# A change to a kernel

A Trainium2 kernel in raw Bass. Each change is traced through the code before it is run; then its result is given, and at the end why.

## The inputs

From the reference program:

~~~python
kernel_name = 'mk_adaln_d1_jaxref_r8_7fcaa9'
~~~

The reference program's inputs, by name, type and shape:

~~~text
L0_attn_x: float32 [8, 256, 256]
L0_attn_W_qkv: float32 [8192, 256]
L0_attn_W_z: float32 [4096, 256]
L0_attn_W_b: float32 [32, 256]
L0_attn_W_a: float32 [32, 256]
L0_attn_conv_w: float32 [8192, 4]
L0_attn_dt_bias: float32 [32]
L0_attn_A_log: float32 [32]
L0_attn_norm_w: float32 [128]
L0_attn_W_out: float32 [256, 4096]
L0_ffn_w_gate: float32 [256, 1024]
L0_ffn_w_up: float32 [256, 1024]
L0_ffn_w_down: float32 [1024, 256]
L0_c: float32 [8, 256]
L0_wmod: float32 [256, 1536]
~~~

## The kernel

This version passes the check below. Parts that the changes do not touch are left out, as marked.

~~~python
from collections import namedtuple
from contextlib import ExitStack
import concourse.bass as bass
from concourse import mybir
ALU = mybir.AluOpType
ACT = mybir.ActivationFunctionType
AXX = mybir.AxisListType.X
F32 = mybir.dt.float32
F16 = mybir.dt.float16
P = 128
HP = P // 2
B, T, C = 8, 256, 256
NK, PV = 16, 2
NV = NK * PV
TAPS = 4
FF = 1024
CK = C // P
BG = 2
NB = B // BG
CH = T // P
TL = BG * CH
TOK = BG * T
U = TL * PV
NT = B * CH
STEPS = NK * NB
LOOP = 2 * NB
LEVELS = (2, 4, 8, 16, 32, 64)
NL = len(LEVELS)
YL = NL - 1
PLANES = 4
UNITS = NT
HEADROOM = TL + 1
EPS_LN, EPS_RMS, EPS_K2 = 1e-5, 1e-6, 1e-24
KQ_SCALE = 16.0
# ... lines 35 to 41 stand in the diff
COLS_READY = 4
QCOLS, ZCOL, OCOL, WCOLS = 512, 1024, 1536, 2048
Step = namedtuple("Step", "hp i")
def adaln_deltanet_ffn(nc, x, wh, nw, wba, dtb, alog, wgate, wup, wdown, cT, wmod, out):
    with ExitStack() as ctx:
        def sb(name, shape, dt=F32):
            return ctx.enter_context(nc.sbuf_tensor(name, shape, dt))
        S = {}
        def sig(name):
            if name not in S:
                S[name] = ctx.enter_context(nc.semaphore(name))
            return S[name]
        def need(eng, name, count):
            if count <= 0:
                return
            eng.wait_ge(sig(name), count)
        bank = [ctx.enter_context(nc.psum_tensor(f"bank{i}", [P, 512], F32)) for i in range(8)]
        bP, bB, bS, bL = bank[0:2], bank[2:4], bank[4:6], bank[6:8]
        ident = sb("ident", [P, P])
        ident16 = sb("ident16", [P, P], F16)
        twoI = sb("twoI", [P, P])
        le = sb("le", [P, P])
        ones = sb("ones", [P, P])
# ... lines 65 to 71 left out
        cols = sb("cols", [P, KINDS, NT, NV])
# ... lines 73 to 76 left out
        cc = sb("cc", [P, 4, TOK])
        n2 = sb("n2", [P, 4, 2, TL])
        n2m = sb("n2m", [P, 4, 2, TL])
        sq = sb("sq", [P, 2, TL, P])
# ... lines 81 to 87 left out
        moving = sb("moving", [P, 2, U, P], F16)
        standing = sb("standing", [P, 2, U, P], F16)
# ... lines 90 to 98 left out
        inv = sb("inv", [P, 2, U, P], F16)
        invT = sb("invT", [P, 2, U, P], F16)
        yl = sb("yl", [P, NL, U, P], F16)
# ... lines 102 to 108 left out
        osc = sb("osc", [P, 2, TL, PV])
# ... lines 110 to 121 left out
        ba_exp, ba_neg, ba_one, ba_dt = (sol[:, i].rearrange("p (t h) -> p t h", h=NV) for i in range(2, 6))
# ... lines 123 to 125 left out
        def wmod_cols(kk, i):
            if kk == 0:
                return setup_pt[:, i * C:i * C + C]
            return setup_pt[:, (6 + i) * C:(7 + i) * C] if i < 2 else wmod_late[:, (i - 2) * C:(i - 1) * C]
# ... lines 130 to 136 left out
        silu_c = f_small[:, 0:CK * B].rearrange("p (k b) -> p k b", k=CK)
# ... lines 138 to 141 left out
        gate_raw, g_abs = (flat(tt[0:B])[:, i * 2 * C:i * 2 * C + 2 * C].rearrange("p (h c) -> p h c", h=2) for i in range(2))
        gate_rows, g_sign = (flat(go[0:B])[:, i * 2 * C:i * 2 * C + 2 * C].rearrange("p (h c) -> p h c", h=2) for i in range(2))
# ... lines 144 to 147 left out
        rank_parts = inv[:].rearrange("p r u s -> p (r u s)").rearrange("p (b k s) -> p b k s", b=NB, k=RANK)
        rank_store = nc.dram_tensor("rank_store", (P, NB, RANK, P), F16, kind="Internal").ap()
        def rank_rows(r, side):
            return (moving, standing)[side][HP:HP + 2 * RANK, r].rearrange("p u s -> p (u s)")
        gate_store = nc.dram_tensor("gate_store", (B, 2 * C), F32, kind="Internal").ap()
# ... lines 153 to 178 left out
        def N(s):
            return s.hp * LOOP + s.i
# ... lines 181 to 221 left out
        def grid(bk):
            return bk[:].rearrange("p (u s) -> p u s", s=P)
        block = ctx.enter_context(nc.Block())
        @block.sync
        def _(sp):
            sp.dma_start(cT_sb, cT).then_inc(sig("x_dma_0"), 16)
            sp.dma_start(x_in[0], x_t[0]).then_inc(sig("x_dma_0"), 16)
            sp.dma_start(setup_pt[:, 0:2 * C], wmod[:, 0, 0:2 * C]).then_inc(sig("cond_dma"), 16)
            sp.dma_start(setup_pt[:, 6 * C:8 * C], wmod[:, 1, 0:2 * C]).then_inc(sig("cond_dma"), 16)
# ... lines 231 to 239 left out
            sp.dma_start(setup_pt[:, 2 * C:6 * C], wmod[:, 0, 2 * C:]).then_inc(sig("setup_dma"), 16)
            sp.dma_start(wmod_late, wmod[:, 1, 2 * C:]).then_inc(sig("setup_dma"), 16)
            def load_weights(head, count):
                need(sp, "w_lo", count * 4)
                need(sp, "wc", count)
# ... lines 245 to 251 stand in the diff
                need(sp, "e_ps", (n - 1) * 2)
                hp_, b_ = n // NB, n % NB
                src = rank_store[8 * hp_:8 * hp_ + 8, b_].rearrange("u k s -> k u s")
                for side in range(2):
# ... lines 256 to 272 stand in the diff
                rows_ = gate_store[4 * half:4 * half + 4, kind * C:kind * C + C]
                return sp.dma_start(dst[:, 4 * half:4 * half + 4], rows_.unsqueeze(0).broadcast_to([P, 4, C]))
# ... lines 275 to 304 left out
        def _(pool):
            gp = nc.gpsimd
            cst = sig("pool_const")
# ... lines 308 to 336 left out
            def rank_masks_upper(r):
                gp.affine_select(out=moving[0:HP, r], in_=moving[0:HP, r], compare_op=ALU.is_ge, fill=0.0, base=1,
                                 pattern=[[0, U], [-1, P]], channel_multiplier=2).then_inc(cst, 1)
# ... lines 340 to 343 left out
            def layernorm_rstd(b):
                ts = slice(b * TL, b * TL + TL)
                pool.wait_ge(sig("ln_aggr"), (b + 1) * TL)
                gp.tensor_tensor(ve[:, ts], mv[:, ts, 1], eps[:, 0:TL], ALU.add).then_inc(sig("ln_eps"), 1)
                pool.wait_ge(sig("ln_eps"), b + 1)
                gp.tensor_tensor(rstd[:, ts], ve[:, ts], mhalf[:, 0:TL], ALU.pow).then_inc(sig("ln_rstd"), 1)
            for b in range(NB):
                layernorm_rstd(b)
                if b == 0:
                    gp.tensor_copy(same[:, 0, :], ident16[:]).then_inc(sig("same_ends"), 1)
                    gp.tensor_copy(same[:, 7, :], ones[:]).then_inc(sig("same_ends"), 1)
# ... lines 355 to 366 stand in the diff
            for r in range(2):
# ... lines 368 to 375 left out
            def split_weights(s):
                if head(s) + 1 >= NK:
                    return
                q, to = blk(s), 1 - par(s)
                need(pool, "w_hi", (head(s) + 1) * 8 + 2 * q + 2)
                qs_ = slice(q * 512, q * 512 + 512)
                gp.tensor_tensor(w16[:, to, 1, qs_], w_raw[:, qs_], w16[:, to, 0, qs_], ALU.subtract).then_inc(sig("w_lo"), 1)
            def queries_low(s):
                n = N(s)
                need(pool, "qh", n + 1)
                need(pool, "kq_ps", n)
                need(pool, "kx_ps", n)
                gp.tensor_tensor(q16[:, 1].rearrange("p t s -> p (t s)"), cc[:, 1],
                                 q16[:, 0].rearrange("p t s -> p (t s)"), ALU.subtract).then_inc(sig("ql"), 1)
            def scaled_low(s):
                n = N(s)
                need(pool, "ush", n + 1)
# ... lines 393 to 406 stand in the diff
                                 ALU.mult).then_inc(sig("b_le"), 1)
            def decay_beta(s):
                n = N(s)
                need(pool, "ex", n * 2 + 2)
                need(pool, "pt", n)
                need(pool, "at", n)
                need(pool, "b_le", n + 1)
                gp.tensor_tensor(e_b[:, :, 1:P + 1], e_raw, b_le[:], ALU.mult).then_inc(sig("eb"), 1)
# ... lines 415 to 427 left out
            def output_scale(s):
# ... lines 429 to 432 left out
                gp.tensor_tensor(osc[:, 0], oss[:], n2m[:, blk(s), 1].unsqueeze(2).broadcast_to([P, TL, PV]),
                                 ALU.add).then_inc(sig("osc"), 1)
                need(pool, "osc", n * 2 + 1)
                need(pool, "go", n)
                gp.tensor_tensor(osc[:, 1].rearrange("p t v -> p (t v)"), osc[:, 0].rearrange("p t v -> p (t v)"),
                                 mhalf[:, 0:U], ALU.pow).then_inc(sig("osc"), 1)
            def scaled_output(s):
                n = N(s)
                need(pool, "osc", n * 2 + 2)
# ... lines 442 to 448 stand in the diff
            def unit_system(s):
# ... lines 450 to 452 left out
                gp.affine_select(out=a1[:, ring(s)], in_=at, compare_op=ALU.not_equal, fill=1.0, base=0,
                                 pattern=[[0, U], [1, P]], channel_multiplier=-1).then_inc(sig("a1"), 1)
            def first_inverse(s):
                n = N(s)
                need(pool, "a1", n + 1)
                need(pool, "tm_ps", (n - 1) * 2)
                gp.tensor_tensor(invT[:, ring(s)], maskT1[:].unsqueeze(1).broadcast_to([P, U, P]), a1[:, ring(s)],
                                 ALU.mult).then_inc(sig("it"), 1)
# ... lines 461 to 464 left out
            def hidden_rstd(j):
                pool.wait_ge(sig("ln_aggr"), NT + j + 1)
# ... lines 467 to 469 left out
                pool.wait_ge(sig("ln_eps"), NB + j + 1)
                gp.tensor_tensor(f_rstd[:, r_], f_ve[:, r_], mhalf[:, 0:1], ALU.pow).then_inc(sig("ln_rstd"), 1)
            def hidden_low(j):
                b, ts = j // TL, slice(j % TL * P, j % TL * P + P)
                pool.wait_ge(sig("f_hi"), j + 1)
                gp.tensor_tensor(h16[:, 1, :, b, ts], h_f[:, j % 4], h16[:, 0, :, b, ts], ALU.subtract).then_inc(sig("f_lo"), 1)
# ... lines 476 to 482 stand in the diff
                    unit_system(s1)
                    first_inverse(s1)
# ... lines 485 to 490 left out
                if s0:
                    queries_low(s0)
                if s3:
# ... lines 494 to 504 stand in the diff
                if s2:
# ... lines 506 to 534 left out
        def _(pe):
            mm = nc.tensor.matmul
            def m(o_, l_, r_, start=True, stop=True):
                return mm(o_, l_, r_, start=start, stop=stop, skip_group_check=True)
            def tr(o_, i_, id_):
                return nc.tensor.transpose(o_, i_, id_)
            def modulation_columns(dst, kinds):
                for k in range(CK):
                    for i_, i in enumerate(kinds):
                        for kk in range(CK):
                            ins = m(dst[:, (k * 2 + i_) * B:(k * 2 + i_ + 1) * B], wmod_cols(kk, i)[:, k * P:k * P + P],
                                    silu_c[:, kk, :], start=(kk == 0), stop=(kk == CK - 1))
                ins.then_inc(sig("modT_ps"), 1)
# ... lines 548 to 570 left out
            m(bank[7][:, 256:256 + 2 * NV], ones[0:1, :], rows).then_inc(sig("rows_ps"), 1)
            pe.wait_ge(sig("rows_upper"), NL)
            for i in range(NL):
                ins = m(bank[6 + i // 4][:, P * (i % 4):P * (i % 4) + P], blockrows[:, i, :], blockrows[:, i, :])
            ins.then_inc(sig("same_ps"), 1)
            gate_products(0)
            turn_input(2)
            turn_input(3)
# ... lines 579 to 592 stand in the diff
                pe.wait_ge(sig("g_log"), 3 + 2 * NB)
                pe.wait_ge(sig("pool_const"), CONSTS - 6)
                pe.wait_ge(sig("ba_done"), 2)
                for i in range(2):
                    for b in range(NB):
                        ins = m(bank[4 + i][:, b * P:b * P + P], sol[:, 1 + i, b * P:b * P + P], le[:])
                    ins.then_inc(sig("cum_ps"), 1)
# ... lines 600 to 605 stand in the diff
                m(bank[7][:], gt[:], gl).then_inc(sig("cum_ps"), 1)
            even_ident = ident16[:].rearrange("p (b h) -> p b h", h=2)[:, :, 0]
# ... lines 608 to 612 left out
            def project(i, s):
                if i == 0:
                    need(pe, "w_lo", (head(s) + 1) * 4 if head(s) else 2)
                    if head(s) == 0:
                        pe.wait_ge(sig("h_split"), blk(s) + 1)
                split_product(bP[i % 2][:],
                              [[weights(s, a, c * QCOLS + i * P, c * QCOLS + i * P + P) for a in range(2)] for c in range(CK)],
                              [[h16[:, a, c, blk(s), :] for a in range(2)] for c in range(CK)]).then_inc(sig("proj_ps"), 1)
            def decay_product(h, s):
                n = N(s)
                need(pe, f"rank_in_{n % 2}", (n // 2 + 1) * 32)
                K_ = HP + 2 * RANK
                for u in range(4 * h, 4 * h + 4):
                    ins = m(bP[h][:, (u % 4) * P:(u % 4) * P + P], standing[0:K_, n % 2, u], moving[0:K_, n % 2, u])
                ins.then_inc(sig("e_ps"), 1)
# ... lines 628 to 640 left out
            def project_output(h, s):
                need(pe, "gw", N(s) * 2 + h + 1)
                for t in range(2 * h, 2 * h + 2):
                    ins = split_product(bP[h][:, (t % 2) * C:(t % 2) * C + C],
                                        [[goT16[:, a, t * PV + p_] for a in range(2)] for p_ in range(PV)],
                                        [[weights(s, a, OCOL + p_ * C, OCOL + p_ * C + C) for a in range(2)] for p_ in range(PV)])
# ... lines 647 to 661 stand in the diff
                for t in range(TL):
                    ins = tr(bB[1][:, t * P:t * P + P], kn[:, ring(s), t], ident[:])
                ins.then_inc(sig("knt_ps"), 1)
# ... lines 665 to 668 left out
            def key_key(s):
                need(pe, "kh", N(s) + 1)
                need(pe, "kl", N(s) + 1)
                for t in range(TL):
                    ins = key_pairs(bB[0][:, t * P:t * P + P], s, t, k16, t)
                ins.then_inc(sig("kk_ps"), 1)
            def key_query(s):
                need(pe, "kl", N(s) + 1)
                need(pe, "ql", N(s) + 1)
                for t in range(TL):
                    ins = key_pairs(bB[1][:, t * P:t * P + P], s, t, q16, t)
                ins.then_inc(sig("kq_ps"), 1)
# ... lines 681 to 802 left out
            def bank_project(i, s0, s2):
# ... lines 804 to 817 left out
            def bank_decays(h, s0, s3):
                if s3:
                    need(pe, "gw", N(s3) * 2 + h + 1)
                else:
                    need(pe, f"conv{2 + h}", N(s0) * 3 + 3)
# ... lines 823 to 825 left out
            def bank_z(h, s0, s3):
                if s3:
# ... lines 828 to 834 stand in the diff
                if s1:
# ... lines 836 to 849 left out
                    turn_values(0, s1)
# ... lines 851 to 858 stand in the diff
                    need(pe, "kx", N(s1) + 1)
                    need(pe, "kxl", N(s1) + 1)
                    turn_values(1, s1)
# ... lines 862 to 869 stand in the diff
                if s0:
                    need(pe, "vv", N(s0) * 2 - 1)
                    turn_keys(s0)
# ... lines 873 to 883 left out
                    level_right(2, s1)
# ... lines 885 to 892 stand in the diff
                    level_rows(3, s1)
# ... lines 894 to 935 left out
            def turn_hidden(j):
                pe.wait_ge(sig("xn"), NT + j + 1)
                bk = bank[7 - j // 2] if j < TL else bank[1]
# ... lines 939 to 979 left out
            def down_part(j, hh, first, last):
                bk = bank[j % 2] if j >= NT - 4 else bank[0]
# ... lines 982 to 1034 left out
            for hh in range(2):
                for j in (NT - 2, NT - 1):
                    down_part(j, hh, hh == 0, hh == 1)
# ... lines 1038 to 1043 stand in the diff
                qs_ = slice(q * 512, q * 512 + 512)
                A(w_raw[:, qs_], w_raw[:, qs_], ACT.Copy, scale=W_SCALE).then_inc(sig("w_hi"), 1)
                act.wait_ge(sig("w_hi"), head_ * 8 + 2 * q + 1)
                A(w16[:, to, 0, qs_], w_raw[:, qs_], ACT.Copy).then_inc(sig("w_hi"), 1)
            def tap_weights(to):
                raw = w_raw[:, WCOLS:].rearrange("p (b j) -> p b j", j=TAPS)
# ... lines 1050 to 1055 stand in the diff
            act.wait_ge(sig("modT_ready"), 1)
            for b in range(NB):
                for k in range(CK):
                    act.wait_ge(sig("xnT_ps"), b * CK + k + 1)
                    for g in range(BG):
                        s_ = b * BG + g
                        A(hT[:, b, k, g * T:g * T + T], bank[b % 2 * 2 + k][:, g * T:g * T + T], ACT.Identity,
                          scale=modT[:, k * 6 + 1, s_:s_ + 1], bias=modT[:, k * 6, s_:s_ + 1]).then_inc(sig("hT"), 1)
                act.wait_ge(sig("hT"), (b + 1) * CK * BG)
                A(h16[:, 0, :, b, :], hT[:, b], ACT.Copy).then_inc(sig("h_high"), 1)
# ... lines 1066 to 1069 left out
                    weights_high(0, 0, 3)
                    tap_weights(0)
# ... lines 1072 to 1077 stand in the diff
            act.wait_ge(sig("ba_exp"), 1)
            A(ba_neg, ba_exp, ACT.Ln, bias=1.0).then_inc(sig("ba_exp"), 1)
            def rank_high():
# ... lines 1081 to 1093 stand in the diff
                    ins = A(cols[:, EG + i], bk[:].rearrange("p (t h) -> p t h", h=NV), ACT.Exp)
                ins.then_inc(sig("logs_read"), 1)
            def last_tap(i, s):
# ... lines 1097 to 1107 left out
                A(cc[:, i], bP[i % 2][:], ACT.Copy, scale=wc[:, par(s), i, 3:4]).then_inc(sig("tap"), 1)
            def split_weights(s):
# ... lines 1110 to 1123 left out
                    tap_weights(1 - par(s))
            def squares(i, s):
# ... lines 1126 to 1132 stand in the diff
                need(act, "rn", n + 1)
                need(act, "knt_ps", n - 1)
                for t in range(TL):
                    A(kn[:, ring(s), t], bB[0][:, t * P:t * P + P], ACT.Copy, scale=rn[:, t:t + 1]).then_inc(sig("kn"), 1)
            def keys_turned(s):
                n = N(s)
                need(act, "knt_ps", n + 1)
                need(act, "kx_ps", n)
                A(k16[:, 0], grid(bB[1]), ACT.Copy).then_inc(sig("kh"), 1)
            def queries_high(s):
                n = N(s)
                need(act, "conv1", n * 3 + 3)
                need(act, "kq_ps", n)
                need(act, "kx_ps", n)
                A(q16[:, 0].rearrange("p t s -> p (t s)"), cc[:, 1], ACT.Copy).then_inc(sig("qh"), 1)
            def cross_kept(s):
# ... lines 1149 to 1152 left out
                A(kx16[:, ring(s), 0].rearrange("p g i s -> p (g i) s"), grid(bB[1]), ACT.Copy,
                  scale=1.0 / KQ_SCALE).then_inc(sig("kx"), 1)
            def values_turned(p_, s):
# ... lines 1156 to 1159 left out
                A(v[:, ring(s), :, p_], grid(bB[p_]), ACT.Copy).then_inc(sig("vv"), 1)
            def decay_exp(h, s):
                n = N(s)
                need(act, "e_ps", n * 2 + h + 1)
                need(act, "eb", n)
                A(e_raw[:, 4 * h:4 * h + 4], grid(bP[h]), ACT.Exp).then_inc(sig("ex"), 1)
            def high_half(s):
                n = N(s)
                need(act, "at", n + 1)
                need(act, "al", n)
                A(a_hi[:], at, ACT.Copy).then_inc(sig("ah"), 1)
            def inverse_odds(s):
# ... lines 1172 to 1178 stand in the diff
                need(act, "left_ps", N(s) * NL + l + 1)
                A(lefts(inv[:, ring(s)], l), halves(bL[0], l), ACT.Copy).then_inc(sig("x_ready"), 1)
            def inverse_right(l, s):
                need(act, "right_ps", N(s) * NL + l + 1)
                need(act, "left_ps", N(s) * NL + l + 1)
                A(rights(invT[:, ring(s)], l), halves(bL[1], l), ACT.Copy).then_inc(sig("xt_ready"), 1)
            def level_rows_last(s):
# ... lines 1186 to 1189 left out
                A(yl[HP:P, YL, :, 0:HP], bL[0][HP:P, :].rearrange("p (u s) -> p u s", s=HP), ACT.Copy,
                  scale=-1.0).then_inc(sig("yt"), 1)
# ... lines 1192 to 1197 left out
            def first_scaled(s):
# ... lines 1199 to 1204 left out
                for g in range(BG):
                    for p_ in range(PV):
                        c_ = (g * PV + p_) * P
                        A(us[:, c_:c_ + P], bS[0][:, c_:c_ + P], ACT.Copy,
                          scale=col(BSUF, s, 2 * g, p_)).then_inc(sig("us"), 1)
# ... lines 1210 to 1226 left out
            def query_part(s):
# ... lines 1228 to 1230 left out
                for g in range(BG):
                    for p_ in range(PV):
                        c_ = (g * PV + p_) * P
                        A(qs[:, c_:c_ + P], bS[0][:, c_:c_ + P], ACT.Copy,
                          scale=col(EG, s, 2 * g + 1, p_)).then_inc(sig("qs"), 1)
# ... lines 1236 to 1247 left out
            def z_tanh(h, s):
# ... lines 1249 to 1251 left out
                A(zth[:, 2 * h:2 * h + 2].rearrange("p t d -> p (t d)"), bP[h][:], ACT.Tanh,
                  scale=0.5 / W_SCALE).then_inc(sig("z_tanh"), 1)
# ... lines 1254 to 1271 left out
            def hidden_turned(j):
                b, g, ts = j // TL, j // CH, slice(j % TL * P, j % TL * P + P)
# ... lines 1274 to 1279 left out
                bk = bank[7 - j // 2] if j < TL else bank[1]
# ... lines 1281 to 1285 left out
                A(h16[:, 0, :, b, ts], h_f[:, j % 4], ACT.Copy).then_inc(sig("f_hi"), 1)
            def gate_silu(u):
# ... lines 1288 to 1291 left out
                for hf in range(2):
                    act.wait_ge(sig("gate_ps"), u * 2 + hf + 1)
                    A(f_gate[:, hf * 512:hf * 512 + 512], bank[2 + u % 2 * 2 + hf][:], ACT.Silu,
                      scale=1.0 / W_SCALE).then_inc(sig("f_silu"), 1)
            def magnitude(u):
# ... lines 1297 to 1303 stand in the diff
                    refined(s2)
# ... lines 1305 to 1313 left out
                if s2:
# ... lines 1315 to 1330 stand in the diff
                    first_kept(s2)
# ... lines 1332 to 1358 left out
                if s1:
# ... lines 1360 to 1368 stand in the diff
                if s1:
                    z_tanh(0, s1)
                if s0:
                    keys_turned(s0)
# ... lines 1373 to 1417 left out
        def _(dve):
# ... lines 1419 to 1421 left out
                V.tensor_scalar(c_th, c_th, 1.0, 0.5, ALU.add, ALU.mult).then_inc(sig("silu_c"), 1)
                dve.wait_ge(sig("silu_c"), 2)
                V.tensor_tensor(silu_c, c_th, cT_sb, ALU.mult).then_inc(sig("silu_c"), 1)
# ... lines 1425 to 1438 left out
            def modulation(part, src):
                modT_k = modT[:].rearrange("p (k m) b -> p k m b", m=6)
                dve.wait_ge(sig("modT_ps"), part + 1)
                V.tensor_copy(modT_k[:, :, 3 * part:3 * part + 2],
                              src.rearrange("p (k i b) -> p k i b", k=CK, i=2)).then_inc(sig("modT_copied"), 1)
                dve.wait_ge(sig("modT_copied"), part + 1)
                plus = modT_k[:, :, 3 * part + 1]
                V.tensor_scalar(plus, plus, 1.0, None, ALU.add).then_inc(sig("modT_ready"), 1)
            def level_masks():
                dve.wait_ge(sig("same_ps"), 1)
                dve.wait_ge(sig("same_ends"), 2)
                V.tensor_copy(same[:, 1:5].rearrange("p l s -> p (l s)"), bank[6][:]).then_inc(sig("same_ready"), 1)
                V.tensor_copy(same[:, 5:7].rearrange("p l s -> p (l s)"), bank[7][:, 0:2 * P]).then_inc(sig("same_ready"), 1)
                dve.wait_ge(sig("same_ready"), 2)
                V.tensor_tensor(mask[:], same[:, 0:7], same[:, 1:8], ALU.subtract).then_inc(sig("mask_steps"), 1)
            def level_masks_diagonal():
                dve.wait_ge(sig("mask_steps"), 3)
                V.tensor_tensor(mask[:], mask[:], ident16[:].unsqueeze(1).broadcast_to([P, 7, P]), ALU.add).then_inc(sig("mask_done"), 1)
                V.scalar_tensor_tensor(maskT1[:], ident16[:], 2.0, maskT1[:], ALU.mult, ALU.subtract).then_inc(sig("mask_done"), 1)
# ... lines 1458 to 1462 left out
                V.tensor_scalar(g_sign, gate_raw, 0.0, 2.0, ALU.is_ge, ALU.mult).then_inc(sig("gate_rows"), 1)
                V.scalar_tensor_tensor(g_abs, gate_raw, -1.0, gate_raw, ALU.mult, ALU.max).then_inc(sig("gate_rows"), 1)
                dve.wait_ge(sig("gate_rows"), 2)
                V.tensor_scalar(g_sign, g_sign, -1.0, None, ALU.add).then_inc(sig("gate_rows"), 1)
                dve.wait_ge(sig("gate_rows"), 3)
                V.scalar_tensor_tensor(gate_rows, g_abs, GUARD, g_sign, ALU.max, ALU.mult).then_inc(sig("gate_rows"), 1)
                dve.wait_ge(sig("gate_rows"), 4)
                V.tensor_scalar(gate_rows[:, 1], gate_rows[:, 1], 1.0 / W_SCALE, None, ALU.mult).then_inc(sig("gate_rows"), 1)
# ... lines 1471 to 1481 left out
            def decay_logs():
# ... lines 1483 to 1499 left out
                dve.wait_ge(sig("g_log"), 3 + NB)
                for b in range(NB):
                    V.tensor_tensor(log_fine[:, b], five(glog)[:, b], log_coarse[:, b], ALU.subtract).then_inc(sig("g_log"), 1)
            def rank_low():
                for i in range(2):
# ... lines 1505 to 1520 stand in the diff
            layernorm(0)
            modulation(0, bank[7][:, 288:320])
# ... lines 1523 to 1527 left out
            layernorm(3)
# ... lines 1529 to 1534 stand in the diff
                    need(dve, "tap", n * 4 + i + 1)
                else:
                    need(dve, f"conv{i}", n * 3 + j - 1)
                dst = cc[:, i].rearrange("p (g t) -> p g t", g=BG)[:, :, j:T]
# ... lines 1539 to 1541 left out
            def squared_norms(i, s):
# ... lines 1543 to 1555 stand in the diff
                need(dve, "kh", N(s) + 1)
                V.tensor_tensor(k16[:, 1], grid(bB[1]), k16[:, 0], ALU.subtract).then_inc(sig("kl"), 1)
# ... lines 1558 to 1562 left out
            def decayed_keys(s):
# ... lines 1564 to 1568 left out
                V.tensor_tensor(at.rearrange("p (t v) s -> p t v s", v=PV),
                                e_b[:, :, 0:P].rearrange("p (t v) s -> p t v s", v=PV),
                                grid(bB[0]).unsqueeze(2).broadcast_to([P, TL, PV, P]), ALU.mult).then_inc(sig("at"), 1)
            def decayed_queries(s):
# ... lines 1573 to 1579 left out
            def first_inverse(s):
                n = N(s)
                need(dve, "h_ps", (n - 1) * 2)
                need(dve, "x0_ps", n + 1)
                V.tensor_tensor(evens(inv[:, ring(s)]), bB[0][:].rearrange("p (u b) -> p u b", u=U),
                                mask[:, 0].rearrange("p (b h) -> p b h", h=2)[:, :, 0].unsqueeze(1).broadcast_to([P, U, HP]),
                                ALU.mult).then_inc(sig("iv"), 1)
# ... lines 1587 to 1717 left out
            def gate_down(j):
                dve.wait_ge(sig("down_ps"), j + 1)
                dve.wait_ge(sig("f_gf"), 32)
                need(dve, f"out_dma_{j % 2}", j // 2 * 16)
# ... lines 1722 to 1728 stand in the diff
                    level_rows(0, s1)
                if s0:
                    convolve(0, 2, s0)
                if s1:
# ... lines 1733 to 1746 stand in the diff
                    convolve(2, 1, s0)
                    convolve(2, 2, s0)
                    convolve(2, 3, s0)
# ... lines 1750 to 1754 left out
                if s0:
                    convolve(3, 2, s0)
                    squared_norms(0, s0)
                if s3:
# ... lines 1759 to 1766 stand in the diff
                        gate_weights_low(0)
# ... lines 1768 to 1774 stand in the diff
                if s2:
# ... lines 1776 to 1780 left out
                        gate_weights_low(3)
# ... lines 1782 to 1793 stand in the diff
                    decayed_queries(s0)
                    decayed_keys(s0)
# ... lines 1796 to 1889 left out
~~~

## The check

Each version is built for the chip and then run in the instruction-level simulator with its race detector on. The run must end, and the outputs must be finite and agree with the reference within bounds. A version can fail by a data race, a semaphore race, a deadlock, NaN or inf, wrong values, a read of memory that it has not written, or a refusal by the build. The simulator fills memory that was never written with NaN and refuses most reads of bytes that still belong to an earlier tile.

## Change 1, to the kernel above

~~~diff
--- before.py
+++ after.py
@@ -35,7 +35,7 @@
 GUARD = 0.25
 LOG_LEAST, LOG_GRID, LOG_NONE = -80.0, 49152.0, -60000.0
 RANK = 4
-CONSTS = 22
+CONSTS = 18
 W_SCALE = 64.0
 Y_SCALE = P ** 0.5 / (2.0 * W_SCALE * W_SCALE)
 BETA, EG, NEGP, BSUF, KINDS = 0, 1, 2, 3, 4
@@ -245,7 +245,7 @@
                 sp.dma_start(w_raw[:], wh[head]).then_inc(sig("w_dma"), 16)
             load_weights(1, 1)
             sp.wait_ge(sig("beta_rank"), 2)
-            sp.dma_start(rank_store, rank_parts).then_inc(sig("gate_dma"), 16)
+            sp.dma_start(rank_store[:, 0], rank_parts[:, 0]).then_inc(sig("gate_dma"), 16)
             sp.wait_ge(sig("gate_dma"), 16)
             sp.wait_ge(sig("pool_const"), CONSTS)
             def load_rank(n):
@@ -256,17 +256,20 @@
                     dst = rank_rows(n % 2, side)[side:2 * RANK:2].rearrange("k (u s) -> k u s", s=P)
                     sp.dma_start(dst, src).then_inc(sig(f"rank_in_{n % 2}"), 16)
             load_rank(0)
+            sp.dma_start(rank_store[:, 1:NB], rank_parts[:, 1:NB]).then_inc(sig("gate_dma"), 16)
+            sp.wait_ge(sig("gate_dma"), 32)
             load_rank(1)
-            sp.wait_ge(sig("gate_rows"), 5)
-            sp.dma_start(gate_store, gate_rows.rearrange("p h c -> p (h c)")).then_inc(sig("gate_dma"), 16)
             for n in range(2, STEPS):
                 load_rank(n)
+                if n == 2:
+                    sp.wait_ge(sig("gate_rows"), 5)
+                    sp.dma_start(gate_store, gate_rows.rearrange("p h c -> p (h c)")).then_inc(sig("gate_dma"), 16)
                 if n % NB == 0 and n // NB + 1 < NK:
                     load_weights(n // NB + 1, n // NB + 1)
             sp.wait_ge(sig("w_lo"), NK * 4)
             sp.wait_ge(sig("wc"), NK)
             sp.dma_start(wg_raw, wgate.rearrange("p k n -> p (k n)")).then_inc(sig("w_dma"), 16)
-            sp.wait_ge(sig("gate_dma"), 32)
+            sp.wait_ge(sig("gate_dma"), 48)
             def load_inputs(b):
                 sp.dma_start(x_f[b % 2], x_t[b]).then_inc(sig(f"f_x_{b % 2}"), 16)
             def load_gates(dst, kind, half):
@@ -355,12 +358,7 @@
             first_weights_low(0)
             first_weights_low(1)
             gp.memset(e_b[:], 0.0).then_inc(cst, 1)
-            gp.memset(moving[0:HP], LOG_NONE).then_inc(cst, 1)
-            gp.memset(standing[0:HP], 1.0).then_inc(cst, 1)
-            pool.wait_ge(cst, CONSTS - 8)
-            gp.memset(moving[HP:HP + 2 * RANK], -1.0).then_inc(cst, 1)
-            gp.memset(standing[HP:HP + 2 * RANK], 1.0).then_inc(cst, 1)
-            pool.wait_ge(cst, CONSTS - 6)
+            pool.wait_ge(sig("rank_rows"), 3)
             for r in range(2):
                 rank_masks(r)
             pool.wait_ge(cst, CONSTS - 2)
@@ -393,14 +391,14 @@
                 gp.tensor_tensor(us16[:, 1], us, us16[:, 0], ALU.subtract).then_inc(sig("usl"), 1)
             def key_norm(s):
                 n = N(s)
-                need(pool, "n2m", n + 1)
+                need(pool, "n2k", n + 1)
                 need(pool, "kn", n * 4)
                 gp.tensor_tensor(rn[:], n2m[:, blk(s), 0], mhalf[:, 0:TL], ALU.pow).then_inc(sig("rn"), 1)
             def masked_beta(s):
                 n = N(s)
                 need(pool, "eb", n)
-                if n == 0:
-                    pool.wait_ge(sig("cols_ready"), COLS_READY)
+                if n < 2:
+                    pool.wait_ge(sig("cols_ready"), COLS_READY * (n + 1))
                 ts = slice(blk(s) * TL, blk(s) * TL + TL)
                 gp.tensor_tensor(by_tiles(b_le[:]), over_tiles(le[:]),
                                  cols[:, BETA, ts, head_cols(s)].unsqueeze(3).broadcast_to([P, TL, PV, P]),
@@ -442,7 +440,7 @@
                 need(pool, "zo", n + 1)
                 need(pool, "gt_ps", n * 2)
                 if n == 0:
-                    pool.wait_ge(sig("gate_dma"), 32)
+                    pool.wait_ge(sig("gate_dma"), 48)
                 gp.tensor_tensor(go[:], osq[:],
                                  osc[:, 1].rearrange("p t v -> p (t v)").unsqueeze(2).broadcast_to([P, U, P]),
                                  ALU.mult).then_inc(sig("go"), 1)
@@ -476,7 +474,15 @@
             def add_residual(j):
                 pool.wait_ge(sig("yo_mul"), j + 1)
                 gp.tensor_tensor(yo[j % 2], yo[j % 2], y_acc[:, j], ALU.add).then_inc(sig("yo_ready"), 1)
+            def first_body(s0):
+                queries_low(s0)
+                key_norm(s0)
+                masked_beta(s0)
+                decay_beta(s0)
+                split_weights(s0)
             def body(s0, s1, s2, s3):
+                if s0 and N(s0) == 0:
+                    return first_body(s0)
                 if s3:
                     gate_output(s3)
                 if s1:
@@ -494,11 +500,8 @@
                     scaled_output(s3)
                 if s0:
                     split_weights(s0)
-                    if N(s0) > 0:
-                        key_norm(s0)
+                    key_norm(s0)
                     masked_beta(s0)
-                    if N(s0) == 0:
-                        key_norm(s0)
                     decay_beta(s0)
             def last_bodies(s0, s1, s2, s3):
                 gate_output(s3)
@@ -579,14 +582,12 @@
             for b in range(1, NB):
                 gate_products(b)
             def modulation_rest():
-                pe.wait_ge(sig("logs_read"), 2)
-                pe.wait_ge(sig("beta_rank"), 2)
                 for h, i in enumerate((2, 5)):
                     for kk in range(CK):
-                        ins = m(bank[4][0:B, h * C:h * C + C], silu_c[:, kk, :], wmod_cols(kk, i), start=(kk == 0),
+                        ins = m(bank[2][0:B, h * C:h * C + C], silu_c[:, kk, :], wmod_cols(kk, i), start=(kk == 0),
                                 stop=(kk == CK - 1))
                 ins.then_inc(sig("mod_ps"), 1)
-                modulation_columns(bank[5], (3, 4))
+                modulation_columns(bank[3], (3, 4))
             pe.wait_ge(sig("modT_ready"), 1)
             pe.wait_ge(sig("hT"), NB * CK * BG)
             def rank_sums():
@@ -600,6 +601,7 @@
             def decay_sums():
                 pe.wait_ge(sig("same_ready"), 2)
                 pe.wait_ge(sig("rows_ready"), 2)
+                pe.wait_ge(sig("modT_ready"), 2)
                 gl = glog.rearrange("p t h -> p (t h)")
                 m(bank[3][:], le[:], gl)
                 m(bank[6][:], lt[:], gl)
@@ -647,15 +649,20 @@
                 ins.then_inc(sig("y_ps"), 1)
             def turn_keys(s):
                 need(pe, "conv0", N(s) * 3 + 3)
+                if N(s) == 0:
+                    pe.wait_ge(sig("mod_copied"), 1)
                 for t in range(TL):
                     ins = tr(bB[0][:, t * P:t * P + P], cc[:, 0, t * P:t * P + P], ident[:])
                 ins.then_inc(sig("kt_ps"), 1)
             def turn_queries(s):
                 need(pe, "conv1", N(s) * 3 + 3)
+                bk = bB[1]
                 if N(s) == 0:
-                    pe.wait_ge(sig("logs_read"), 3)
+                    pe.wait_ge(sig("logs_read"), 1)
+                    pe.wait_ge(sig("beta_rank"), 1)
+                    bk = bS[0]
                 for t in range(TL):
-                    ins = tr(bB[1][:, t * P:t * P + P], cc[:, 1, t * P:t * P + P], ident[:])
+                    ins = tr(bk[:, t * P:t * P + P], cc[:, 1, t * P:t * P + P], ident[:])
                 ins.then_inc(sig("qt_ps"), 1)
             def turn_normed(s):
                 need(pe, "kn", N(s) * 4 + 4)
@@ -828,7 +835,29 @@
                     need(pe, "ya", N(s3) * 2 + h + 1)
                 else:
                     need(pe, "ex", N(s0) * 2 + h + 1)
+            def first_body(s0):
+                project(0, s0)
+                project(1, s0)
+                modulation_rest()
+                rank_sums()
+                bank_project(2, s0, None)
+                project(2, s0)
+                turn_keys(s0)
+                turn_queries(s0)
+                decay_sums()
+                bank_project(3, s0, None)
+                project(3, s0)
+                bank_decays(0, s0, None)
+                decay_product(0, s0)
+                pe.wait_ge(sig("logs_read"), 3)
+                turn_normed(s0)
+                bank_decays(1, s0, None)
+                decay_product(1, s0)
+                key_query(s0)
+                key_key(s0)
             def body(s0, s1, s2, s3):
+                if s0 and N(s0) == 0:
+                    return first_body(s0)
                 if s0:
                     bank_project(0, s0, s2)
                     project(0, s0)
@@ -851,8 +880,6 @@
                 if s0:
                     bank_project(2, s0, s2)
                     project(2, s0)
-                    if N(s0) == 0:
-                        rank_sums()
                 if s1:
                     level_right(0, s1)
                     level_rows(1, s1)
@@ -862,8 +889,6 @@
                 if s0:
                     bank_project(3, s0, s2)
                     project(3, s0)
-                    if N(s0) == 0:
-                        decay_sums()
                 if s1:
                     level_left(1, s1)
                     level_right(1, s1)
@@ -885,8 +910,6 @@
                 if s0:
                     need(pe, "vv", N(s0) * 2)
                     turn_queries(s0)
-                    if N(s0) == 0:
-                        modulation_rest()
                 if s2:
                     query_state(s2)
                 if s1:
@@ -1038,6 +1061,9 @@
         @block.scalar
         def _(act):
             A = nc.scalar.activation
+            act.wait_ge(sig("pool_const"), 1)
+            every = lambda lo, hi: ones[lo:hi].unsqueeze(1).broadcast_to([hi - lo, 2 * U, P])
+            A(moving[0:HP].rearrange("p r u s -> p (r u) s"), every(0, HP), ACT.Copy, scale=LOG_NONE).then_inc(sig("rank_rows"), 1)
             act.wait_ge(sig("x_dma_0"), 32)
             A(c_th, cT_sb, ACT.Tanh, scale=0.5).then_inc(sig("silu_c"), 1)
             def weights_high(to, head_, q):
@@ -1050,6 +1076,10 @@
                 A(wc[:, to, 0], raw[:, 0], ACT.Copy, scale=1.0 / W_SCALE)
                 A(wc[:, to, 1], raw[:, 1], ACT.Copy, scale=KQ_SCALE / W_SCALE)
                 A(wc[:, to, 2:4], raw[:, 2:4], ACT.Copy, scale=1.0 / W_SCALE).then_inc(sig("wc"), 1)
+            A(moving[HP:HP + 2 * RANK].rearrange("p r u s -> p (r u) s"), every(HP, HP + 2 * RANK), ACT.Copy,
+              scale=-1.0).then_inc(sig("rank_rows"), 1)
+            A(standing[0:HP + 2 * RANK].rearrange("p r u s -> p (r u) s"), every(0, HP + 2 * RANK),
+              ACT.Copy).then_inc(sig("rank_rows"), 1)
             act.wait_ge(sig("w_dma"), 16)
             weights_high(0, 0, 0)
             weights_high(0, 0, 1)
@@ -1072,6 +1102,9 @@
             act.wait_ge(sig("rows_ps"), 1)
             A(expA, bank[7][:, 256 + NV:256 + 2 * NV], ACT.Exp).then_inc(sig("rows_ready"), 1)
             A(dtb_b, bank[7][:, 256:256 + NV], ACT.Copy).then_inc(sig("rows_ready"), 1)
+            act.wait_ge(sig("same_ps"), 1)
+            for u in range(U):
+                A(yl[:, :, u], ident16[:].unsqueeze(1).broadcast_to([P, NL, P]), ACT.Copy).then_inc(sig("yl_ready"), 1)
             act.wait_ge(sig("ba_done"), 5)
             A(ba_exp, ba_neg, ACT.Exp).then_inc(sig("ba_exp"), 1)
             A(ba_one, ba[:, :, 0:NV], ACT.Exp, scale=-1.0).then_inc(sig("ba_exp"), 1)
@@ -1081,13 +1114,9 @@
                 for i in range(2):
                     act.wait_ge(sig("cum_ps"), i + 1)
                     A(rank_parts[:, :, 2 * i], bank[4 + i][:].rearrange("p (b s) -> p b s", s=P), ACT.Copy).then_inc(sig("logs_read"), 1)
-            def level_start():
-                act.wait_ge(sig("same_ps"), 1)
-                for u in range(U):
-                    A(yl[:, :, u], ident16[:].unsqueeze(1).broadcast_to([P, NL, P]), ACT.Copy).then_inc(sig("yl_ready"), 1)
             def gates_kept():
                 act.wait_ge(sig("mod_ps"), 1)
-                A(gate_raw, bank[4][0:B, :].rearrange("p (h c) -> p h c", h=2), ACT.Copy).then_inc(sig("mod_copied"), 1)
+                A(gate_raw, bank[2][0:B, :].rearrange("p (h c) -> p h c", h=2), ACT.Copy).then_inc(sig("mod_copied"), 1)
             def decay_factors():
                 act.wait_ge(sig("cum_ps"), 3)
                 for i, bk in enumerate((bank[3], bank[6], bank[7])):
@@ -1126,7 +1155,7 @@
                 n = N(s)
                 need(act, ("kt_ps", "qt_ps")[i], n + 1)
                 need(act, "n2", n * 2)
-                A(sq[:, i], grid(bB[i]), ACT.Square).then_inc(sig(f"sq{i}"), 1)
+                A(sq[:, i], grid(bS[0] if i and n == 0 else bB[i]), ACT.Square).then_inc(sig(f"sq{i}"), 1)
             def keys_normed(s):
                 n = N(s)
                 need(act, "kt_ps", n + 1)
@@ -1172,7 +1201,7 @@
                 n = N(s)
                 need(act, "h_ps", (n - 1) * 2)
                 if n == 0:
-                    act.wait_ge(sig("gate_dma"), 16)
+                    act.wait_ge(sig("gate_dma"), 32)
                 A(odds(inv[:, ring(s)]), ident16[:].rearrange("p (b h) -> p b h", h=2)[:, :, 1].unsqueeze(1)
                   .broadcast_to([P, U, HP]), ACT.Copy).then_inc(sig("io"), 1)
             def inverse_left(l, s):
@@ -1297,7 +1326,27 @@
                 need(act, "f_adj", u * 3)
                 act.wait_ge(sig("f_h"), u * 2 + 2)
                 A(f_rank_in, f_h[u % 2], ACT.Abs).then_inc(sig("f_abs"), 1)
+            def first_body(s0):
+                last_tap(0, s0)
+                last_tap(1, s0)
+                gates_kept()
+                rank_high()
+                last_tap(2, s0)
+                queries_high(s0)
+                squares(0, s0)
+                squares(1, s0)
+                decay_factors()
+                keys_normed(s0)
+                last_tap(3, s0)
+                decay_exp(0, s0)
+                keys_turned(s0)
+                split_weights(s0)
+                decay_exp(1, s0)
+                inverse_odds(s0)
+                high_half(s0)
             def body(s0, s1, s2, s3):
+                if s0 and N(s0) == 0:
+                    return first_body(s0)
                 if s0:
                     last_tap(0, s0)
                 if s2:
@@ -1315,16 +1364,12 @@
                     scaled_high(s2)
                 if s0:
                     last_tap(2, s0)
-                    if N(s0) == 0:
-                        rank_high()
                     queries_high(s0)
                 if s1:
                     inverse_right(0, s1)
                     values_turned(0, s1)
                 if s0:
                     last_tap(3, s0)
-                    if N(s0) == 0:
-                        decay_factors()
                 if s1:
                     inverse_left(1, s1)
                 if s2:
@@ -1360,9 +1405,6 @@
                     inverse_left(3, s1)
                 if s0:
                     decay_exp(1, s0)
-                    if N(s0) == 0:
-                        gates_kept()
-                        level_start()
                     keys_normed(s0)
                 if s2:
                     output_squares(s2)
@@ -1505,16 +1547,18 @@
                     dve.wait_ge(sig("logs_read"), i + 1)
                     V.tensor_tensor(rank_parts[:, :, 2 * i + 1], bank[4 + i][:].rearrange("p (b s) -> p b s", s=P),
                                     rank_parts[:, :, 2 * i], ALU.subtract).then_inc(sig("beta_rank"), 1)
-                V.reciprocal(cols[:, BETA], ba_one).then_inc(sig("beta_rank"), 1)
-            def step_columns():
+            def beta_columns(part, ts):
+                V.reciprocal(cols[:, BETA, ts], ba_one[:, ts]).then_inc(sig("beta_rank"), 1)
+            def step_columns(part, ts):
                 dve.wait_ge(sig("logs_read"), 3)
-                V.tensor_scalar(cols[:, NEGP], cols[:, NEGP], -KQ_SCALE ** -2, None, ALU.mult).then_inc(sig("cols_ready"), 1)
-                dve.wait_ge(sig("beta_rank"), 3)
-                V.scalar_tensor_tensor(cols[:, BSUF], cols[:, BSUF], KQ_SCALE, cols[:, BETA], ALU.mult,
+                V.tensor_scalar(cols[:, NEGP, ts], cols[:, NEGP, ts], -KQ_SCALE ** -2, None, ALU.mult).then_inc(sig("cols_ready"), 1)
+                dve.wait_ge(sig("beta_rank"), 3 + part)
+                V.scalar_tensor_tensor(cols[:, BSUF, ts], cols[:, BSUF, ts], KQ_SCALE, cols[:, BETA, ts], ALU.mult,
                                        ALU.mult).then_inc(sig("cols_ready"), 1)
-                dve.wait_ge(sig("cols_ready"), 2)
-                V.tensor_scalar(cols[:, BETA], cols[:, BETA], KQ_SCALE ** -2, None, ALU.mult).then_inc(sig("cols_ready"), 1)
-                V.tensor_scalar(cols[:, EG], cols[:, EG], KQ_SCALE ** -2, None, ALU.mult).then_inc(sig("cols_ready"), 1)
+                dve.wait_ge(sig("cols_ready"), COLS_READY * part + 2)
+                V.tensor_scalar(cols[:, BETA, ts], cols[:, BETA, ts], KQ_SCALE ** -2, None, ALU.mult).then_inc(sig("cols_ready"), 1)
+                V.tensor_scalar(cols[:, EG, ts], cols[:, EG, ts], KQ_SCALE ** -2, None, ALU.mult).then_inc(sig("cols_ready"), 1)
+            early, late = slice(0, TL), slice(TL, NT)
             silu_condition()
             layernorm_stats(0)
             layernorm_stats(1)
@@ -1529,6 +1573,8 @@
             for b in range(1, NB):
                 low_hidden(b)
             decay_columns()
+            level_masks()
+            decay_logs()
             def convolve(i, j, s):
                 n = N(s)
                 if j == 1:
@@ -1543,13 +1589,16 @@
                 n = N(s)
                 need(dve, f"sq{i}", n + 1)
                 V.tensor_reduce(n2[:, blk(s), i], sq[:, i], AXX, ALU.add).then_inc(sig("n2"), 1)
-            def guarded_norms(s):
-                n = N(s)
-                need(dve, "n2", n * 2 + 2)
-                need(dve, "osc", (n - 4) * 2 + 1)
+            def guarded_keys(s):
+                n = N(s)
+                need(dve, "n2", n * 2 + 1)
                 need(dve, "rn", n - 3)
                 V.tensor_scalar(n2m[:, blk(s), 0], n2[:, blk(s), 0], EPS_K2, KQ_SCALE ** -2, ALU.max,
                                 ALU.mult).then_inc(sig("n2k"), 1)
+            def guarded_queries(s):
+                n = N(s)
+                need(dve, "n2", n * 2 + 2)
+                need(dve, "osc", (n - 4) * 2 + 1)
                 V.tensor_scalar(n2m[:, blk(s), 1], n2[:, blk(s), 1], EPS_K2 * KQ_SCALE ** 2,
                                 P * EPS_RMS * KQ_SCALE ** -2, ALU.max, ALU.mult).then_inc(sig("n2m"), 1)
             def keys_low(s):
@@ -1722,7 +1771,32 @@
                 bk = bank[j % 2] if j >= NT - 4 else bank[0]
                 V.tensor_tensor(yo[j % 2], bk[:, (j % 2) * C:(j % 2) * C + C], gates_f[:, j // CH],
                                 ALU.mult).then_inc(sig("yo_mul"), 1)
+            def first_body(s0):
+                for j in range(1, TAPS):
+                    convolve(0, j, s0)
+                rank_low()
+                for j in range(1, TAPS):
+                    convolve(1, j, s0)
+                modulation(1, bank[3][:, 0:32])
+                for j in range(1, TAPS):
+                    convolve(2, j, s0)
+                squared_norms(0, s0)
+                guarded_keys(s0)
+                beta_columns(0, early)
+                step_columns(0, early)
+                for j in range(1, TAPS):
+                    convolve(3, j, s0)
+                keys_low(s0)
+                squared_norms(1, s0)
+                guarded_queries(s0)
+                level_masks_diagonal()
+                dve.wait_ge(sig("mask_done"), 2)
+                decayed_queries(s0)
+                decayed_keys(s0)
+                first_inverse(s0)
             def body(s0, s1, s2, s3):
+                if s0 and N(s0) == 0:
+                    return first_body(s0)
                 if s0:
                     convolve(0, 1, s0)
                 if s1:
@@ -1733,14 +1807,12 @@
                     cross_low(s1)
                 if s0:
                     convolve(0, 3, s0)
-                    if N(s0) == 0:
-                        decay_logs()
-                        level_masks()
                     convolve(1, 1, s0)
                     convolve(1, 2, s0)
                     convolve(1, 3, s0)
-                    if N(s0) == 0:
-                        rank_low()
+                    if N(s0) == 1:
+                        beta_columns(1, late)
+                        step_columns(1, late)
                 if s1:
                     level_rows(1, s1)
                 if s0:
@@ -1759,8 +1831,6 @@
                     output_low(0, s3)
                 if s0:
                     convolve(3, 3, s0)
-                    if N(s0) == 0:
-                        step_columns()
                 if s1:
                     level_rows(3, s1)
                     if not s0:
@@ -1768,7 +1838,8 @@
                         gate_weights_low(1)
                 if s0:
                     squared_norms(1, s0)
-                    guarded_norms(s0)
+                    guarded_keys(s0)
+                    guarded_queries(s0)
                 if s3:
                     output_low(1, s3)
                     add_output(0, s3)
@@ -1782,12 +1853,9 @@
                 if s2:
                     output_sums(s2)
                 if s0:
-                    if N(s0) == 0:
-                        level_masks_diagonal()
-                        modulation(1, bank[5][:, 0:32])
+                    keys_low(s0)
+                    if N(s0) == 1:
                         guard_gates()
-                        dve.wait_ge(sig("mask_done"), 2)
-                    keys_low(s0)
                 if s3:
                     add_output(1, s3)
                 if s0:
~~~

### Trace

1. Hunks, in order.
- `CONSTS` 22→18.
- SP: `rank_store` is written in two parts. The gate store moves into the `n == 2` trip, and the final `gate_dma` wait becomes 48.
- Pool: four memsets of `moving`/`standing` go, replaced by a wait on `rank_rows` 3. `key_norm` waits on `n2k`. `masked_beta` waits 4, then 8. The `go` guard becomes 48. A `first_body` is added.
- PE: `modulation_rest` uses banks 2 and 3 and loses two waits. `decay_sums` gains `modT_ready` 2, `turn_keys` gains `mod_copied`, and the first `turn_queries` goes to bank 4. A `first_body` is added.
- ACT: three fills feed `rank_rows`, and the `yl` fill moves earlier. `gates_kept` reads bank 2, the first `squares(1)` reads bank 4, and `inverse_odds` waits 32. A `first_body` is added.
- DVE: beta and step columns split into early and late halves, and the norm guards split in two. `level_masks` and `decay_logs` move ahead of the bodies, and `guard_gates` moves to step 1. A `first_body` is added.

2. Does `CONSTS` still match its increments? The old wait `CONSTS - 8` = 14 followed `e_b`, `moving` and `standing`, so `e_b` was the 12th. Two more memsets made 16 = `CONSTS - 6`. Now `e_b` is still the 12th and 18−6 = 12. The masks reach 16 = `CONSTS - 2`, and the upper masks reach 18. The PE wait in `rank_sums` at 12 covers the same constants as before.

3. Are the ACT fills legal and ordered? `moving` and `standing` have 2·U = 16 blocks of 128, and `every` gives [rows, 16, 128], so the shapes match. Start partitions are 0 and 64. LOG_NONE = −60000 lies inside fp16 range. Pool waits `rank_rows` 3 before masking, and SP waits `pool_const` 18 before `load_rank` writes rows 64..71. The read of `ones` rests on `pool_const` 1; which constant Pool fills first is in lines left out.

4. Does `gate_dma` count cleanly? SP issues part 0 and waits 16, then `load_rank(0)` reads only `[.., 0]`. Parts 1..3 follow, SP waits 32, and then `load_rank(1)` reads b=1. The gate store takes it to 48, issued only after the 32 was seen, so no two increments can stand in for each other. `inverse_odds` overwrites `inv`, which holds `rank_parts`, only after 32, when both stores have landed.

5. Can the moved gate store block? `load_rank(2)` needs `e_ps` 2, from both step-0 decay products. Then SP waits `gate_rows` 5, from DVE in body 1. The next load is n=3, and step 2's rows were issued before the wait. Pool's `go` write for step 0 is in body 3, so no loop forms.

6. Banks 2 and 3 in PE `first_body`. Earlier xnT data there is read by ACT into `hT`, and PE waits `hT` for NB·CK·BG = 16 beforehand. Bank 2 is rewritten by `turn_keys`, closed by `mod_copied` 1. Bank 3 is rewritten by `decay_sums` after `modT_ready` 2, which follows the copy out of bank 3. `turn_normed` then writes bank 3 only after `logs_read` 3.

7. Bank 4. `rank_sums` fills it, ACT reads it (`logs_read` 1) and DVE reads it (`beta_rank` 1). `turn_queries` waits on both, and `squares(1)` selects `bS[0]` for n = 0. Later reuse of bank 4 follows `turn_normed`'s wait on `kn` 4, which ACT issues after `squares(1)`; ACT is strict FIFO.

8. The waits removed from `modulation_rest` were `logs_read` 2 and `beta_rank` 2. Do they leave bank 5 open? `decay_product` waits `rank_in_0` 32, whose DMAs SP issued after `beta_rank` 2, so bank 5's last reader is ordered. The wait on the `wmod` DMA was not in the function before either; it sits in lines left out.

9. Deadlock walk of the first bodies.
- PE projects 0 and 1, runs `modulation_rest`, then `rank_sums` on `g_log` 11; `decay_logs` now precedes the bodies.
- ACT does taps 0 and 1, `gates_kept` (`mod_ps`), `rank_high`.
- DVE does convolve 0, `rank_low`, convolve 1, `modulation(1)`.
- PE does project 2, keys (conv0 3), queries (conv1 3), `decay_sums`.
- ACT tap 2, `queries_high`, both squares and `decay_factors` (`cum_ps` 3) follow.
- DVE `sq0` → `n2` 1 → `n2k` 1. Pool `rn` 1, after `ql` which only needs `qh`. ACT `kn`.

10. Second half. PE `project(3)` and `decay_product(0)` do not need `kn`. ACT tap 3, then `decay_exp(0)`, then `keys_turned` on `knt_ps`. DVE convolve 3 precedes `keys_low`, so `bank_decays(1)`'s `conv3` wait is met. `ex` 2 lets Pool make `eb`, and DVE then decays. DVE `first_inverse` waits `x0_ps` 1, whose producer is unprinted and not called by name in PE `first_body`. If PE issues it in body 1, what is printed ahead of it there (project 0 of step 1) needs no DVE body-1 result; the rest is unseen.

11. Column halves. Part 0: `beta_rank` 3, `cols_ready` 1..4. Part 1: `beta_rank` 4, wait 4+2 = 6, end 8. Pool waits 4 at step 0 and 8 at step 1. Steps 0 and 1 use blocks 0 and 1, and `early` covers exactly tiles 0..3. Step 1's other readers come after its `b_le`, `eb` and `at`. `ba_one` lives in `sol` until body 1; the printed writers named for s2 begin in body 2.

12. Does `n2k` suffice for `rn`? It is incremented by the write of plane 0, the only plane `key_norm` reads. Plane 1 is read in `output_scale`, three bodies later; that function's waits before that read are left out.

13. The early `yl` fill keeps `same_ps` 1. PE issues that before `turn_input(2)`, and ACT has already consumed all the hT work, so it cannot stall. Whether `yl` or `moving`, or `tt` beyond `gate_raw` and `g_abs`, overlay other setup data cannot be read from the printed lines.

14. The printed lines close every moved access. The riskiest is the bank 4 transpose, closed by `logs_read` 1 and `beta_rank` 1. Remaining doubt lies in unseen aliases and the first Pool constant. The forecast is a pass; failing that, a data race would be likeliest.

Verdict before the run: it passes the check (chance of passing: 72 in 100).

### Result

The version failed with a data race.

~~~text
RaceCondition: Single-core race (core 0)
WRITE(inv) without proper synchronization with prior op READ(inv) that updates gate_dma to 32, but this WRITE only waited on gate_dma >= 16. The prior op is SDMA packets on HWDGE queue of SP (qSPDynamicHW) engines 0,1,2,3,4,5,6,7,8,9,10,11,12,13,14,15 (#19 on engine 0).
Prior Instruction I-76 :  SP DMACopy out=[dt.float16@rank_store_set+512:[[2048, 128], [1, 1536]]] in=[dt.float16@inv_set+512:[[2048, 128], [1, 1536]]] queue=qSPDynamicHW mode=Copy oob_is_err=True cce_op=AluOpType.bypass single_packet=False ant_dge_precooked=True  update:S[gate_dma]+=16
Current Instruction I-42589 : DVE TensorTensor wait:S[x0_ps]>=1 out=[dt.float16@inv_set:[[2048, 128], [2, 512]]] in=[dt.float32@bank2_set:[[512, 128], [1, 512]], dt.float16@mask_set:[[896, 128], [0, 8], [2, 64]]] op=AluOpType.mult  update:S[iv]++1
~~~

## Trying a fix

The write is DVE's `first_inverse` on `evens(inv[:, ring(s)])` at step 0: even elements 0 to 1022 of `inv`. The prior read is SP's store of `rank_parts[:, 1:NB]`, elements 512 to 2047, which raises `gate_dma` to 32. They share elements 512 to 1022.

Before the change, one store read all of `inv`, and SP waited 16 before any later load, so decay products carried that ordering. Now `load_rank(0)` follows the first part alone. What DVE has seen, `x0_ps` 1 included, proves only 16. The added line that stores `rank_parts[:, 1:NB]` sets the fault off; the 32 in `inverse_odds` binds only ACT.

DVE needs its own wait for 32 at step 0, before its write. Moving the store back would undo the split; ring 1 follows in DVE order.

~~~diff
--- before.py
+++ after.py
@@ -1631,4 +1631,6 @@
                 need(dve, "h_ps", (n - 1) * 2)
                 need(dve, "x0_ps", n + 1)
+                if n == 0:
+                    dve.wait_ge(sig("gate_dma"), 32)
                 V.tensor_tensor(evens(inv[:, ring(s)]), bB[0][:].rearrange("p (u b) -> p u b", u=U),
                                 mask[:, 0].rearrange("p (b h) -> p b h", h=2)[:, :, 0].unsqueeze(1).broadcast_to([P, U, HP]),
~~~

At 32 both rank stores have landed, so DVE no longer overwrites bytes still being read. The gate store's increment to 48 is issued after SP's own wait for 32, so it cannot stand in for an earlier part. SP reaches the second store without anything DVE does after `first_inverse`, so no loop forms. The remaining risk is a fault hidden behind this one: `guard_gates` and the late `ba_one` read aliases of `tt` and `sol` in body 1, whose other writers are partly unprinted. Chance of passing: 77 in 100.

The patched version passed the check.

The pass confirms that the wait for 32 in `first_inverse` at step 0 closes the reported overlap, and that no later fault stops this run; the patched version was not run on a chip. The patch cures the fault and undoes no line of the change. The producer of `x0_ps` is in lines left out, so that DVE had seen only 16 rests on the message, and that no loop forms is borne out by the passing run. The individual hunks were not tested alone.

## Why change 1 failed

The rule is the Trainium skill's, from its DMA page: only the full completion count shows that a transfer is finished. An engine that overwrites a DMA's source therefore needs order after that count, or after something else that follows the reads; DVE had neither, so a chip lacks the order too; whether the store would ever lag that far is not run. Before the change the single store completed at 16, which already protected DVE's write.

The trace in hindsight. Step 4 fell short. It wrote, rightly for ACT, "`inverse_odds` overwrites `inv`, which holds `rank_parts`, only after 32", and treated ACT as the only overwriter. `inverse_odds` fills just the odd columns; the even ones are DVE's.

Step 10 met DVE's `first_inverse` but asked only about deadlock, and step 14 then claimed that the printed lines close every moved access.

Asking what carries 32 to DVE shows SP's wait, which leads to `load_rank(1)` and so to step 1's `decay_product`; by the message, DVE's write is not ordered after it. ACT's wait would help only if a semaphore posted after it reached DVE first; no printed line does that.

Step 2 also misspoke: the old PE threshold of 16 covered the four removed memsets, and the new 12 does not. This is harmless for `rank_sums`, whose printed operands are `sol` and `le`.

To carry over. When one DMA out of a reused buffer is split so that its last part completes at a higher semaphore count, list every engine that later overwrites the buffer and check that each one, not just the one whose wait was edited, is ordered after the count that completes the parts whose bytes it overwrites.
